# A change to a kernel

A Trainium2 kernel in raw Bass. Each change is traced through the code before it is run; then its result is given, and at the end why.

## The inputs

From the reference program:

~~~python
kernel_name = 'mk_gnn_resnorm_d4_gnn_r32_20a787'
~~~

The reference program's inputs, by name, type and shape:

~~~text
x: float32 [6250, 64]
src: int32 [100000]
dst: int32 [100000]
edge_attr_32: float32 [100000, 32]
edge_type_2: int32 [100000]
L0_gnn_relation_emb: float32 [2, 64]
L0_gnn_att_w: float32 [128, 1]
L0_gnn_att_b: float32 [1]
L0_gnn_W_w: float32 [64, 64]
L0_gnn_W_b: float32 [64]
L1_gnn_W_std: float32 [64, 64]
L1_gnn_a_src_std: float32 [64]
L1_gnn_a_dst_std: float32 [64]
L1_gnn_b_std: float32 [64]
L1_gnn_W_skip: float32 [128, 64]
L1_gnn_a_src_skip: float32 [64]
L1_gnn_a_dst_skip: float32 [64]
L1_gnn_b_skip: float32 [64]
L2_gnn_Wq: float32 [64, 64]
L2_gnn_bq: float32 [64]
L2_gnn_Wk: float32 [64, 64]
L2_gnn_bk: float32 [64]
L2_gnn_Wf: float32 [64, 64]
L2_gnn_bf: float32 [64]
L3_gnn_Wq: float32 [3, 64, 64]
L3_gnn_Wk: float32 [3, 64, 64]
L3_gnn_Wv: float32 [3, 64, 64]
L3_gnn_Wo: float32 [3, 64, 64]
L3_gnn_We: float32 [3, 32, 4]
L3_gnn_Wem: float32 [3, 160, 32]
L3_gnn_bem: float32 [3, 32]
L3_gnn_gn: float32 [3, 64]
L3_gnn_bn: float32 [3, 64]
L3_gnn_ge: float32 [3, 32]
L3_gnn_be: float32 [3, 32]
~~~

## The kernel

This version passes the check below. Parts that the changes do not touch are left out, as marked.

~~~python
from contextlib import ExitStack, contextmanager
import math
import numpy as np
import concourse.bass as bass
from concourse import mybir
F32 = mybir.dt.float32
I32 = mybir.dt.int32
BF16 = mybir.dt.bfloat16
F32R = mybir.dt.float32r
ALU = mybir.AluOpType
ACT = mybir.ActivationFunctionType
AX = mybir.AxisListType
P = 128
N, E, D, DE, NH = 6250, 100000, 64, 32, 4
C = -(-N // P)
NP = P * C
K = 28
CHUNKS = 28
KT = K * CHUNKS
# ... lines 20 to 22 left out
REP = 4
# ... lines 24 to 27 left out
class Link:
    def __init__(self, eng, sem, base=0):
        self.eng, self.sem, self.base, self.n = eng, sem, base, 0
    def __call__(self, ins):
        self.n += 1
        ins.then_inc(self.sem, 1)
        self.eng.wait_ge(self.sem, self.base + self.n)
# ... lines 35 to 71 left out
    def signals(self, names, pairs="", prefix=""):
# ... lines 73 to 75 left out
    def sbuf(self, name, shape, dtype=F32):
        return self.ctx.enter_context(scratch(self.nc, name, shape, dtype))
# ... lines 78 to 106 left out
def bc(ap, n):
    return ap.unsqueeze(len(ap.shape)).to_broadcast([*ap.shape, n])
def mid(ap, n):
    return ap.unsqueeze(1).to_broadcast([ap.shape[0], n, ap.shape[1]])
def flat(ap):
    return ap.rearrange("p a b -> p (a b)")
MASK_ROWS = 16
PE_COLS = 8
ADDED = K - PE_COLS
# ... lines 116 to 118 left out
COLUMN_RING = 2
NG = 7
KEY_W = KT // NG
# ... lines 122 to 132 left out
    return (work, later), (halves, dict(pairs=[P, 2, ADDED, P], hot_pe=[P, PE_COLS, P], heads=[P, 2, PE_COLS, D]))
# ... lines 134 to 137 left out
        halves, pairs = ph.shared("hots", *hots)
        later.update(pairs)
        later["b_rows"] = ph.sbuf("b_rows", [P, 2, K, D])[:]
        first, keys = ph.shared("keys", dict(turn=[P, KT], turned=[P, NG, P]), dict(keys=[P, K, P]))
# ... lines 142 to 144 left out
        later.update(sc_neg=ph.sbuf("sc_neg", [P, CHUNKS, PE_COLS])[:], sc_c=ph.sbuf("sc_c", [P, CHUNKS, PE_COLS])[:],
                     sc_s=ph.sbuf("sc_s", [P, CHUNKS, PE_COLS])[:], sc_rel=ph.sbuf("sc_rel", [P, CHUNKS, PE_COLS])[:])
        banks = ph.psum("banks", [P, 8, 512])[:]
        g.key = ph.sbuf("key", [P, KT])
        g.ones = ph.sbuf("ones", [P, P])
        g.before, g.after = ph.sbuf("before", [P, P]), ph.sbuf("after", [P, P])
        ph.now = ph.block(drained=False)
# ... lines 152 to 159 left out
    b_rows, turn, turned, sc_neg, sc_c, sc_s, sc_rel = (later[n] for n in "b_rows turn turned sc_neg sc_c sc_s sc_rel".split())
# ... lines 161 to 174 left out
    zeros = ph.sbuf("zeros", [P, 1568])
# ... lines 176 to 241 left out
        gp.iota(kpos, [[1, KT]], base=0, channel_multiplier=KT).then_inc(s["pool_link"], 1)
# ... lines 243 to 249 left out
        link = Link(v, s["dve_link"])
# ... lines 251 to 310 left out
        for part, ids in enumerate((hi_f, lo_f)):
# ... lines 312 to 397 left out
    KG = [(k, k + 4) for k in range(0, ADDED, 4)]
# ... lines 399 to 405 left out
    b_rows, pairs, earlier, sums, prod, keys = (tiles[n] for n in "b_rows pairs earlier sums prod keys".split())
    found_d, member_c, member_s, xa, hot_pe, heads = (
        tiles[n] for n in "found_d member_c member_s xa hot_pe heads".split())
    sc_neg, sc_c, sc_s, sc_rel = (tiles[n] for n in "sc_neg sc_c sc_s sc_rel".split())
    b_f = ph.sbuf("b_f", [P, 2, D, K])
# ... lines 411 to 419 left out
    dot = ph.sbuf("dot", [P, C])
    prime = ph.sbuf("prime", [1, 2 * REP])
    found = ph.sbuf("found", [P, PE_COLS])
# ... lines 423 to 436 left out
    LINKS = 11
# ... lines 438 to 582 left out
        def add_column(q0, i, end=False):
# ... lines 584 to 617 left out
        act.sem_inc(s["b_turned"], 1)
# ... lines 619 to 696 left out
        gp.wait_ge(s["x_spread"], 16 * C)
GC = C // NG
# ... lines 699 to 708 stand in the diff
SET = C // SETS
RING = 6
# ... lines 711 to 717 stand in the diff
    R = D + 2 * H
    TW = {"gat": D + 2, "dot": 2 * D, "multi": 2 * D + DE if update else 2 * D}[kind]
    BW = {"gat": 1, "dot": D, "multi": D + DE if update else D}[kind]
    EW = DE if kind == "multi" else 1
    tiles = dict(b_f=[P, 2, BW, K], values=[P, 2, R, K], state=[P, K, R], e_rows=[P, 2, K, EW],
# ... lines 723 to 731 stand in the diff
    return dict(rows=[P, 2, K, TW]), tiles
class Picks:
    def __init__(self, nc, g, ph, kind, ahead, cols=None):
# ... lines 735 to 741 stand in the diff
            self.hot = ph.sbuf("hot", [P, 2, X // 2, SETS, P], F32R)
            self.pair = ph.sbuf("pair", [P, 2, SETS, KF, SET], F32R)
        else:
            self.hot = ph.sbuf("hot", [P, 2, X, SETS, P], F32R)
            self.pair = g.pair
# ... lines 747 to 753 stand in the diff
    act.wait_ge(pk.s["keys_loaded"], 16 * n)
    for j in range(SETS):
        last = nc.scalar.activation(pk.hot[:, place, :, j, :], pk.keys[:], ACT.Abs,
                                    bias=g.row[:, j * SET:j * SET + 1], scale=-1.0)
    last.then_inc(pk.s["hot_link"], 1)
def one_hots_end(nc, act, pk, n, place):
    X = pk.X
    act.wait_ge(pk.s["hot_link"], n)
    for i0, i1 in ((0, X // 2), (X // 2, X)):
        part = pk.hot[:, place, i0:i1].rearrange("p x s e -> p (x s e)")
        last = nc.scalar.activation(part, part, ACT.Relu, bias=1.0, scale=-1.0)
    last.then_inc(pk.s["hot_made"], 1)
def half_hots(nc, g, act, pk, n, m, first=False):
    if not first:
        act.wait_ge(pk.s["cols_done"], pk.X * (n - 2) + 2 * (m + 1))
    act.wait_ge(pk.s["keys_loaded"], 16 * n)
    for j in range(SETS):
        last = nc.scalar.activation(pk.hot[:, m, :, j, :], pk.keys[:, 2 * m:2 * m + 2, :], ACT.Abs,
                                    bias=g.row[:, j * SET:j * SET + 1], scale=-1.0)
# ... lines 773 to 778 stand in the diff
    link(nc.vector.tensor_scalar(heads.bitcast(I32), part.bitcast(I32), HIGH, None, ALU.bitwise_and))
    nc.vector.tensor_copy(pk.pair[:, 0, j].rearrange("p w c -> p c w"), heads)
    nc.vector.tensor_tensor(pk.pair[:, 1, j].rearrange("p w c -> p c w"), part, heads,
                            ALU.subtract).then_inc(pk.s["pairs_made"], 1)
    v.wait_ge(pk.s["pairs_made"], j + 1)
# ... lines 784 to 786 left out
def edges(nc, g, ph, banks, rows, tiles, ready, kind, pk=None, a=None, update=False, clear=None, ahead=0, cols=None):
    H = NH if kind == "multi" else 1
    FZ = D + H
    R = FZ + H
# ... lines 791 to 795 left out
    BW = spread.shape[1]
    seed0 = D + 1 if kind == "gat" else 0
    states = g.d_e72 if kind == "multi" else g.d_e66
    multi = kind == "multi"
    EW = DE if multi else 1
    G4 = K // 4
    HALVES = ((0, 4), (4, G4))
    wide_rows = kind != "gat"
    MR = SPREAD_ROWS if wide_rows else 1
# ... lines 805 to 812 stand in the diff
        SCANS = [(f, min(f + FR, FZ), 0) for f in range(0, FZ, FR)]
    FA = SCANS[len(SCANS) // 2 - 1][1]
    X = pk.X if pk else 0
    EARLY = X // 2
    KG = K - X
    s = ph.signals("pool_steps sp_steps we_read state_init dve_link logits_done exps_done loaded e_turned e_copied "
# ... lines 819 to 833 stand in the diff
    given = ph.sbuf("given", [P, FZ])
    carry = ph.sbuf("carry", [P, D]) if kind != "gat" else None
# ... lines 836 to 839 left out
    stat = ph.sbuf("stat", [P, 2, K])
# ... lines 841 to 858 stand in the diff
    ps_eT, ps_em, ps_both, ps_same, ps_w, ps_keep = (
        banks[:, 0], banks[:, 1:3], banks[:, 1:4], banks[:, 5, 256:], banks[:, 5], banks[:, 6:8])
    if kind == "gat":
# ... lines 862 to 865 left out
    weights = ps_w[:, 0:H * K].rearrange("p (h k) -> p h k", k=K)
    keep_z = ps_w[:, H * K:2 * H * K].rearrange("p (h k) -> p h k", k=K)
# ... lines 868 to 876 stand in the diff
    block = ph.now
    def pairs(eng, body):
        with eng.Fori(0, LOOPS - 1 if X else LOOPS) as t:
            for b in range(2):
                body(t, b, True)
        if X:
            for b in range(2):
                body(LOOPS - 1, b, False)
    @block.sync
    def _(sp):
        if multi:
            sp.dma_start(w_cat[:], a["w_cat"]).then_inc(s["loaded"], 16)
            if not update:
# ... lines 890 to 896 stand in the diff
            sp.wait_ge(s["zeros_set"], 1)
        sp.wait_ge(ready["spread_done"], 16 * C)
        if update:
            sp.dma_start(em_rows[:, 0], edge_rows(g.d_em)[:, 0:K, :]).then_inc(s["em_loaded"][0], 16)
        for c in range(2):
            if c:
                sp.wait_ge(s["b_turned"], c)
            sp.dma_start(b_rows[:], edge_rows(spread)[:, c * K:c * K + K, :]).then_inc(s["b_loaded"], 16)
        def one(t, b, more):
            chunk = 2 * t + b
            cols = bass.ds(chunk * K, K)
            if multi:
# ... lines 909 to 911 left out
                sp.dma_start(e_rows[:, b], edge_rows(g.d_edge)[:, cols, :]).then_inc(s["e_loaded"][b], 16)
            sp.wait_ge(s["b_turned"], chunk + 2)
            sp.dma_start(b_rows[:], edge_rows_after(spread, 2 * K)[:, cols, :]).then_inc(s["b_loaded"], 16)
            if update:
                sp.sem_inc(s["sp_steps"], 1)
                sp.wait_ge(s["norm_filled"], chunk + 1)
# ... lines 918 to 924 stand in the diff
                    sp.wait_ge(picks["hot_made"], chunk + AH + 3)
                    sp.dma_start(keys, step_keys(g, X, chunk + AH + 4 + AT)).then_inc(picks["keys_loaded"], 16)
            if clear is not None:
                sp.dma_start(edge_rows(clear)[:, cols, :], mid(zeros[:], K)).then_inc(s["e_stored"][b], 16)
# ... lines 929 to 934 left out
        if update:
            sp.wait_ge(s["em_loaded"][0], 16 * (CHUNKS + 1))
# ... lines 937 to 940 left out
    def _(gp):
# ... lines 942 to 951 left out
        with gp.Fori(1 if X else 0, LOOPS) as t:
            for b in range(2):
                gather(t, b, KG)
        gp.wait_ge(ready["spread_done"], 16 * C)
# ... lines 956 to 961 stand in the diff
            for half, (q0, q1) in enumerate(HALVES):
                act.wait_ge(s["e_turned"], 2 * n + half + 1)
                nc.scalar.copy(flat(e_T[:, q0:q1, :]), ps_eT[:, 0:(q1 - q0) * P]).then_inc(s["e_copied"], 1)
        def widen_mask(start):
# ... lines 966 to 978 stand in the diff
            act.wait_ge(s["em_copied"], chunk + 2)
            act.dma_start(edge_rows(g.d_em)[:, cols, :], em_out[:]).then_inc(s["em_stored"][0], 16)
        def turn_b(chunk, b):
# ... lines 982 to 988 stand in the diff
            if update:
# ... lines 990 to 995 stand in the diff
        for b in range(2):
# ... lines 997 to 1002 stand in the diff
            if dot and (more or b == 0):
                half_hots(nc, g, act, pk, chunk + 2, 1)
            if multi and not update:
                turn_e(chunk)
            if update:
# ... lines 1008 to 1010 left out
                nc.scalar.activation(sq[:], norm, ACT.Square).then_inc(s["squared"], 1)
# ... lines 1012 to 1015 left out
                act.dma_start(edge_rows(g.d_edge)[:, cols, :], e_rows[:, b]).then_inc(s["e_stored"][b], 16)
            if wide_rows:
                act.wait_ge(s["q_done"], chunk + 1)
# ... lines 1019 to 1025 stand in the diff
            if multi:
                nc.scalar.activation(keep_z[:, :, 1:], factors[:, 0, :, 1:], ACT.Exp)
            nc.scalar.activation(first_f[:], factors[:, 0, :, 0], ACT.Exp).then_inc(s["exps_done"], 1)
            for h in range(H):
                wide = nc.scalar.activation(keep[:, h * FR:(h + 1) * FR, 1:], mid(factors[:, 0, h, 1:], FR), ACT.Exp)
# ... lines 1031 to 1037 stand in the diff
            else:
                act.wait_ge(s["spread_done"], (PARTS + 1) * (chunk + 1) + 1)
            if update:
# ... lines 1041 to 1046 left out
            nc.scalar.copy(state[:, :, FA:], values[:, b, FA:, :].rearrange("p f k -> p k f")).then_inc(s["states_turned"], 1)
            act.wait_ge(s["states_turned"], chunk + 3)
# ... lines 1049 to 1054 stand in the diff
        act.wait_ge(s["stored"], 16 * (CHUNKS + 1))
        for b in range(2):
            if update:
                act.wait_ge(s["e_stored"][b], 16 * (LOOPS + 1))
        if multi:
            act.wait_ge(s["em_stored"][0], 16 * (CHUNKS + 1))
    @block.tensor
    def _(pe):
        def columns(n, place, first=False):
            pe.wait_ge(picks["hot_made"], n)
            for i in range(X):
# ... lines 1066 to 1070 left out
                for j in range(SETS):
                    for part in range(2):
                        mm = nc.tensor.matmul(ps_cols[i], hot[:, place, i, j, :], flat(g.pair[:, part, j]),
                                              start=(j, part) == (0, 0), stop=(j, part) == (SETS - 1, 1))
                mm.then_inc(picks["cols_done"], 1)
        def wide_columns(n, first=False):
            for i in range(X):
                pe.wait_ge(picks["hot_made"], 2 * (n - 1) + i // 2 + 1)
                if not first or i >= 2:
                    pe.wait_ge(picks["cols_taken"], X * (n - 1) + i - 1)
                for h in range(2):
                    for j in range(SETS):
                        for part in range(2):
                            mm = nc.tensor.matmul(ps_cols[i][:, h], hot[:, i // 2, i % 2, j, :],
# ... lines 1085 to 1091 stand in the diff
                for b in range(2):
                    wide_columns(2 * t + b + 2)
            wide_columns(CHUNKS)
            pe.wait_ge(picks["cols_taken"], X * CHUNKS)
        elif X:
            pe.wait_ge(picks["pairs_made"], SETS)
# ... lines 1098 to 1103 left out
        def join_tails():
            pe.wait_ge(s["tails_wide"], 1)
            if multi:
                pe.wait_ge(s["em_copied"], CHUNKS + 1)
            nc.tensor.transpose(ps_t[0:FZ, 0:P], g.tail[:, 0:FZ], g.ident[:])
            nc.tensor.transpose(ps_t[0:FZ, P:2 * P], wide[:], g.ident[:]).then_inc(s["tails_turned"], 1)
            pe.wait_ge(s["tails_joined"], 1)
            nc.tensor.transpose(ps_b[:, 0:FZ], sm[:, 0:P], g.ident[0:FZ, 0:FZ])
            nc.tensor.transpose(ps_b[:, FZ:2 * FZ], mx[:, 0:P], g.ident[0:FZ, 0:FZ]).then_inc(s["tails_given"], 1)
        if not multi:
            join_tails()
            return
        pe.wait_ge(s["loaded"], 16 * (2 if update else 1))
        def turn(n, b):
            for half, (q0, q1) in enumerate(HALVES):
                if half:
                    pe.wait_ge(s["e_copied"], 2 * n + 1)
                for q in range(q0, q1):
                    mm = nc.tensor.transpose(ps_eT[:, (q - q0) * P:(q - q0 + 1) * P],
                                             e_columns(b, q), g.ident[:])
                mm.then_inc(s["e_turned"], 1)
        def sums(chunk, b, round_):
            pe.wait_ge(s["em_copied"], chunk + 1)
# ... lines 1127 to 1131 left out
            for i, (q0, q1) in enumerate(HALVES):
                mm = nc.tensor.matmul(ps_em[:, i, 0:(q1 - q0) * P], g.ident[:], em_rows[:, 0, 4 * q0:4 * q1, :],
                                      start=False, stop=False)
            mm.then_inc(s["norm_filled"], 1)
            pe.wait_ge(s["gathered"][b], 16 * KG * (round_ + 1))
            for i, (q0, q1) in enumerate(HALVES):
# ... lines 1138 to 1143 stand in the diff
                if update:
                    sums(chunk, b, t)
                    pe.wait_ge(s["e_ready"][b], t + 1)
                else:
                    pe.wait_ge(s["e_loaded"][b], 16 * (t + 1))
                turn(chunk, b)
                pe.wait_ge(s["em_copied"], chunk + 1)
                for i, q0, q1 in THIRDS:
                    for q in range(q0, q1):
                        if q % 4 == 0:
                            pe.wait_ge(s["e_copied"], 2 * chunk + q // 4 + 1)
                        mm = nc.tensor.matmul(ps_both[:, i, (q - q0) * (16 + P):(q - q0 + 1) * (16 + P)], e_T[:, q, :], w_cat[:],
# ... lines 1156 to 1162 stand in the diff
            if i == 0:
                link(nc.vector.tensor_tensor(member[:], mid(g.iota[:, 0:SET], X),
                                             bc(g.in_set[:, n + AT - 1, PICKED - X:], SET), ALU.is_equal))
            v.wait_ge(picks["cols_done"], X * (n - 1) + i + 1)
            nc.vector.tensor_tensor(found.rearrange("p (h w) c -> p h w c", h=2),
                                    ps_cols[i].rearrange("p h (w c) -> p h w c", c=SET),
                                    member[:, i].unsqueeze(1).unsqueeze(1).to_broadcast([P, 2, HALF, SET]),
# ... lines 1170 to 1175 stand in the diff
                                             ALU.is_equal))
            for i in range(i0, i1):
                v.wait_ge(picks["cols_done"], X * (n - 1) + i + 1)
                nc.vector.tensor_tensor(found[:, i - i0], ps_cols[i].rearrange("p (w c) -> p w c", c=SET),
                                        mid(member[:, i], TW), ALU.mult).then_inc(picks["cols_taken"], 1)
            v.wait_ge(picks["cols_taken"], X * (n - 1) + i1)
# ... lines 1182 to 1185 left out
            v.sem_inc(s["rows_used"][b], 1)
        if dot:
# ... lines 1188 to 1194 stand in the diff
            nc.vector.memset(zeros[:], 0.0).then_inc(s["zeros_set"], 1)
        nc.vector.memset(maxima[:], -BIG)
        nc.vector.memset(values[:, 1], 0.0)
# ... lines 1198 to 1205 left out
        v.sem_inc(s["em_copied"], 1)
# ... lines 1207 to 1209 left out
        def spread_value(chunk, b, start, before):
            v.wait_ge(s["b_turned"], chunk + 1)
            first = b_f[:, b, :, 0]
# ... lines 1213 to 1215 left out
            part = flat(b_f[:, b])
# ... lines 1217 to 1226 left out
        def spread_q(b, i):
            for f0 in range(0, HEAD_ROWS, MR):
                last = nc.vector.tensor_tensor_scan(ps_q[:, f0 * K:(f0 + MR) * K], ps_same[:, 0:MR * K],
# ... lines 1230 to 1237 left out
        def first_em(chunk, b, before):
            v.wait_ge(s["b_turned"], chunk + 1)
            first = b_f[:, b, D:, 0]
            nc.vector.scalar_tensor_tensor(first, before, g.same[:, bass.ds(chunk * K, 1)], first,
                                           ALU.mult, ALU.add).then_inc(s["em_first"], 1)
        def spread_em(chunk, b):
            v.wait_ge(s["em_first"], chunk + 1)
            v.wait_ge(s["mask_ready"], chunk + 1)
            for f0 in range(D, BW, MR):
# ... lines 1247 to 1253 stand in the diff
                take(n, 0, at, 0, EARLY, link)
                take(n, 0, at, EARLY, X, link)
            take(AH + 1, 0, KG, 0, EARLY, link)
            v.wait_ge(ready["spread_done"], 16 * C)
            v.wait_ge(ready["seeded"], 16)
        if wide_rows:
            nc.vector.tensor_copy(carry[:], g.seed[:, 0:D]).then_inc(s["carried"], 1)
        else:
            spread_value(0, 0, 0, g.seed[:, seed0:seed0 + BW])
# ... lines 1263 to 1269 stand in the diff
            link = Link(v, s["dve_link"], chunk * LINKS)
            G, B, V = rows[:, b], b_f[:, b].rearrange("p f k -> p k f"), values[:, b]
# ... lines 1272 to 1280 left out
            v.wait_ge(s["gathered"][b], 16 * (KG * (t + 1) - (X * AH if X and b == 0 else 0)))
# ... lines 1282 to 1327 left out
            if multi:
                v.wait_ge(s["we_ready"], chunk + 1)
# ... lines 1330 to 1332 left out
            for h in range(H):
                last = nc.vector.tensor_tensor_scan(maxima[:, h, 1:], cut_c, logits[:, h], maxima[:, h, 0:1],
# ... lines 1335 to 1337 left out
            link(nc.vector.tensor_tensor(factors[:, 0], maxima[:, :, 0:K], mid(cut_c, H), ALU.add))
            nc.vector.tensor_tensor(factors[:, 0], factors[:, 0], maxima[:, :, 1:], ALU.subtract).then_inc(s["logits_done"], 1)
            v.wait_ge(s["logits_done"], chunk + 1)
# ... lines 1341 to 1347 stand in the diff
            nc.vector.tensor_tensor(V[:, 0:D, :].rearrange("p (h d) k -> p h d k", h=H),
                                    G[:, :, v0:v0 + D].rearrange("p k (h d) -> p h d k", h=H),
                                    weights.unsqueeze(2).to_broadcast([P, H, HF, K]),
# ... lines 1351 to 1356 stand in the diff
            nc.vector.tensor_tensor(given[:, 0:D].rearrange("p (h d) -> p h d", h=H),
                                    before[:, 0:D].rearrange("p (h d) -> p h d", h=H),
# ... lines 1359 to 1366 left out
            for f0, f1, m in SCANS:
                last = nc.vector.tensor_tensor_scan(flat(V[:, f0:f1, :]), flat(keep[:, m:m + f1 - f0, :]),
                                                    flat(V[:, f0:f1, :]), 0.0, ALU.mult, ALU.add)
                if f1 == FA:
                    last.then_inc(s["states_half"], 1)
            last.then_inc(s["states_done"], 1)
            v.wait_ge(s["states_done"], chunk + 1)
# ... lines 1374 to 1380 stand in the diff
        nc.vector.memset(mx[:, 0:1], -BIG)
        nc.vector.memset(sm[:, 0:1], 0.0)
        nc.vector.tensor_copy(g.tail[:, 0:R], values[:, 1, :, K - 1])
        widen_maxima(nc, wide, values[:, 1, FZ:R, K - 1], D, H).then_inc(s["tails_wide"], 1)
        link = Link(v, s["join_link"])
# ... lines 1386 to 1397 left out
PART_BUFS = 2
TURNS = ((0, 4), (4, GC))
assert C == NG * GC and GC <= 8
def node_tiles(kind, width=D, extra=False, w_o=None, out_w=0, out=None, lent=False, **_):
    R = D + 2 * (NH if kind == "multi" else 1)
    summing = kind == "sum"
    tiles = dict(agg=[P, C, D], part=[P, PART_BUFS if summing else 1, 2, REP, GC * D if summing else 1],
                 st=[P, C, 1 if summing else R], own=[P, 1 if summing else GC, D], tmp=[P, GC, D + 2])
    if lent:
        tiles.update(tmp=[P, GC, KF], out=[P, C, out_w - KF], kf=[P, KF_RING, GC, KF])
# ... lines 1408 to 1413 left out
def nodes(nc, g, ph, banks, turned, tiles, kind, rows=None, bias=None, gelu=False, renew=False, w_o=None, h_norm=None, copy=None,
# ... lines 1415 to 1417 left out
    H = NH if kind == "multi" else 1
    FZ = D + H
    R = FZ + H
    states = g.d_e72 if kind == "multi" else g.d_e66
    gat, multi, summing = kind == "gat", kind == "multi", kind == "sum"
# ... lines 1423 to 1447 left out
    part, st, own, heads = (tiles[n] for n in "part st own tmp".split())
# ... lines 1449 to 1453 left out
    both = ph.sbuf("both", [P, FZ])
    merged = ph.sbuf("merged", [P, R])
    bias_sb = ph.sbuf("bias", [P, D])
    gs = ph.sbuf("gs", [P, 2, D])
# ... lines 1458 to 1521 left out
    def _(v):
        link = Link(v, s["dve_link"])
# ... lines 1524 to 1583 left out
        def normalise(j, n=0):
# ... lines 1585 to 1606 left out
            last = nc.vector.tensor_tensor(target, target, bc(stat[:, 1], D), ALU.mult)
            if multi and n == 0:
                link(last)
                link(nc.vector.tensor_tensor(target, target, mid(gs[:, 0], GC), ALU.mult))
                last = nc.vector.tensor_tensor(target, target, mid(gs[:, 1], GC), ALU.add)
# ... lines 1612 to 1615 left out
        def split(j):
            v.wait_ge(s["result_copied"], NB * (j + 1))
            part = kf[:, j % KF_RING] if lent else g.proj[:, slice(*groups[j]), :]
            split_set(nc, g, v, pk, j, heads, part)
        late = 1 if norm else 0
        finish(0)
        for j in range(NG):
            if mix and j + 1 < NG:
                finish(j + 1)
            if norm:
                for n in range(norms):
# ... lines 1627 to 1633 stand in the diff
                split(j)
    def turned_rows(step, j):
        return (agg, agg_T, D) if step == "mix" else (rows, rows_T, width)
    @block.scalar
    def _(act):
        if not summing:
# ... lines 1640 to 1645 stand in the diff
                return
            one_hots(nc, g, act, pk, 1, 1, True)
# ... lines 1648 to 1650 left out
        def functions(j):
            cols = slice(*groups[j])
            if gat:
                act.wait_ge(s["shifted"], j + 1)
                nc.scalar.activation(flat(share[:]), flat(share[:]), ACT.Exp).then_inc(s["exp_done"], 1)
# ... lines 1656 to 1661 left out
        def copy_turned(step, j):
            _, turned_T, w = turned_rows(step, j)
# ... lines 1664 to 1760 left out
    return dict(s, copied=NB * NG)
def layer(nc, g, node, edge=None):
    with phase(nc) as ph:
        turned, rows = ph.shared("turned", *[f for f, _ in (node_tiles(**node), edge_tiles(**edge) if edge else ({}, {}))])
# ... lines 1765 to 1771 stand in the diff
class Graph:
    pass
def build(nc, a, out):
    g = Graph()
    with ExitStack() as ctx:
# ... lines 1777 to 1782 left out
        g.ident, g.iota = sb("ident", [P, P]), sb("iota", [P, P])
        g.pcol = sb("pcol", [P, 1])
        g.row = sb("row", [P, C])
        g.same, g.cut = sb("same", [P, KT + 2 * K]), sb("cut", [P, KT])
        g.src = sb("src", [P, KT + 2 * K], I32)
        g.in_set = sb("in_set", [P, STEPS, PICKED])
# ... lines 1789 to 1792 left out
        g.seed, g.tail = sb("seed", [P, 96]), sb("tail", [P, 72])
# ... lines 1794 to 1800 left out
        g.d_q64, g.d_q96 = dram("d_q64", [NP, 64]), dram("d_q96", [NP, 96])
# ... lines 1802 to 1806 left out
        def w_edges(i):
            return {k: a[k][i] for k in ("w_cat", "e_norm")}
        with scratch(nc, "proj", [P, C, D + 2]) as proj:
          g.proj = proj
          with scratch(nc, "pair", [P, 2, SETS, D + 2, SET], F32R) as pair:
            g.pair = pair
            gat = dict(out=proj, out_w=D + 2, from_sbuf=True, tables=[(g.d_t66, 0, D + 2)],
# ... lines 1814 to 1818 left out
            layer(nc, g, dict(kind="gat", rows=g.xh, bias=a["b_std"], gelu=True, width=2 * D,
                              **dict(gat, weights=g.gat_w[:, 0, :])), dict(kind="gat", clear=g.d_b96, ahead=2))
# ... lines 1821 to 1829 stand in the diff
                              spread=(g.d_b96, 160, 256), seed=(g.d_q96, 96)),
                  dict(kind="multi", a=w_edges(i + 1), update=True))
        layer(nc, g, dict(kind="multi", w_o=a["w_o"][2], h_norm=a["h_norm"][2], store=out))
# ... lines 1833 to 1861 left out
    l3_w0 = np.zeros((D + 1, 192), f)
# ... lines 1863 to 1894 left out
~~~

## The check

Each version is built for the chip and then run in the instruction-level simulator with its race detector on. The run must end, and the outputs must be finite and agree with the reference within bounds. A version can fail by a data race, a semaphore race, a deadlock, NaN or inf, wrong values, a read of memory that it has not written, or a refusal by the build. The simulator fills memory that was never written with NaN and refuses most reads of bytes that still belong to an earlier tile.

## Change 1, to the kernel above

~~~diff
--- before.py
+++ after.py
@@ -699,10 +699,12 @@
 GROUPS = [(j * GC, (j + 1) * GC) for j in range(NG)]
 COLS = {"gat": 8, "dot": 4}
 FIRST_COLS = 7
+MULTI_COLS = 3
 PICKED = max(COLS.values())
 HALF = D
 KF = 2 * D
 KF_RING = 3
+HOT_RING = 2
 AHEAD = 2
 STEPS = AHEAD + CHUNKS
 SETS = 7
@@ -711,7 +713,7 @@
 KEYS = (STEPS + 1) * PICKED
 KEY_TURNS = [(r, min(r + P, KEYS)) for r in range(0, KEYS, P)]
 assert SETS * SET == C
-def edge_tiles(kind, update=False, clear=None, **_):
+def edge_tiles(kind, update=False, clear=None, cols=None, **_):
     X = COLS.get(kind, 0)
     multi_kind = kind == "multi"
     H = NH if multi_kind else 1
@@ -723,9 +725,12 @@
                  e_T=[P, K // 4 if kind == "multi" else 1, P], sq=[P, K, EW],
                  zeros=[P, 96])
     tiles.update(mx=[D + H, P + 1], sm=[D + H, P + 1], fac=[D + H, 2, P])
-    if kind == "multi":
+    if cols and multi_kind:
+        del tiles["sq"], tiles["zeros"]
+        tiles.update(em_out=[P, K, EW], prod=[P, K, D])
+    elif kind == "multi":
         tiles.update(em_rows=[P, 1, K, EW], em_out=[P, K, EW])
-    if kind != "dot":
+    if kind != "dot" and not (cols and multi_kind):
         tiles.update(b_rows=[P, K, BW], prod=[P, K, D if multi_kind else 1])
     if kind == "gat":
         tiles.update(found=[P, X // 2, TW, SET])
@@ -735,7 +740,14 @@
         X = self.X = cols or COLS[kind]
         self.ahead, self.first = ahead, AHEAD - ahead
         self.wide = kind == "dot"
+        self.ring = kind == "multi"
         self.s = ph.signals("hot_link hot_made keys_loaded cols_done cols_taken pair_link pairs_made", prefix="pick_")
+        if self.ring:
+            self.keys = g.h[:, K:K + 2 * X, :].rearrange("p (x a) e -> p x a e", a=2)
+            self.member = g.h[:, K + 2 * X:K + 3 * X, 0:SET]
+            self.hot = ph.sbuf("hot", [P, HOT_RING, SETS, P], F32R)
+            self.pair = ph.sbuf("pair", [P, 2, SETS, KF, SET], F32R)
+            return
         self.keys = ph.sbuf("keys", [P, X, P])
         self.member = ph.sbuf("member", [P, X, SET])
         if self.wide:
@@ -747,7 +759,10 @@
 def step_keys(g, X, step):
     return g.d_key[bass.ds(((step - 1) * PICKED + PICKED - X) * P, X * P)].partition_broadcast(P)
 def load_first_keys(nc, g, sp, pk):
-    sp.dma_start(pk.keys[:], step_keys(g, pk.X, pk.first + 1)).then_inc(pk.s["keys_loaded"], 16)
+    keys = step_keys(g, pk.X, pk.first + 1)
+    if pk.ring:
+        keys = keys.rearrange("p (x a e) -> p x a e", a=2, e=P // 2)
+    sp.dma_start(pk.keys[:], keys).then_inc(pk.s["keys_loaded"], 16)
 def one_hots(nc, g, act, pk, n, place, first=False):
     if not first:
         act.wait_ge(pk.s["cols_done"], pk.X * (n - 2))
@@ -773,6 +788,18 @@
     last.then_inc(pk.s["hot_link"], 1)
     act.wait_ge(pk.s["hot_link"], 2 * (n - 1) + m + 1)
     part = pk.hot[:, m].rearrange("p x s e -> p (x s e)")
+    nc.scalar.activation(part, part, ACT.Relu, bias=1.0, scale=-1.0).then_inc(pk.s["hot_made"], 1)
+def column_hot(nc, g, act, pk, n, i, slot, first=False):
+    q = pk.X * (n - 1) + i
+    if not first:
+        act.wait_ge(pk.s["cols_done"], 2 * (q - 1))
+    act.wait_ge(pk.s["keys_loaded"], 16 * n)
+    for j in range(SETS):
+        last = nc.scalar.activation(pk.hot[:, slot, j, :].rearrange("p (a e) -> p a e", a=2), pk.keys[:, i], ACT.Abs,
+                                    bias=g.row[:, j * SET:j * SET + 1], scale=-1.0)
+    last.then_inc(pk.s["hot_link"], 1)
+    act.wait_ge(pk.s["hot_link"], q + 1)
+    part = pk.hot[:, slot].rearrange("p s e -> p (s e)")
     nc.scalar.activation(part, part, ACT.Relu, bias=1.0, scale=-1.0).then_inc(pk.s["hot_made"], 1)
 def split_set(nc, g, v, pk, j, heads, part):
     link = Link(v, pk.s["pair_link"], j)
@@ -805,8 +832,9 @@
     PARTS = 1
     HEAD_ROWS = D // NH
     HF = D // H
+    ring = multi and pk is not None
     if multi:
-        FR = HF // 2
+        FR = HF // 4 if ring else HF // 2
         SCANS = [(h * HF + f, h * HF + f + FR, h * FR) for h in range(H) for f in range(0, HF, FR)]
     else:
         FR = FZ // 2 + 1 if wide_rows else FZ // 4 + 1
@@ -819,15 +847,19 @@
                    "we_product we_ready em_copied norm_filled pre_ready gelu_done centred squared var_ready rooted tail_saved "
                    "b_loaded b_turned spread_done mask_ready q_first q_done carried em_first em_spread factors_wide states_done states_turned zeros_set "
                    "states_half tails_wide tails_turned join_link tails_shifted tails_exp tails_joined tails_given stored "
-                   "first_link",
+                   "first_link h_kept",
                    "idx_ready e_loaded gathered rows_used e_ready e_stored em_loaded em_stored", "edge_")
     rows = rows["rows"]
-    b_f, values, state, e_rows, e_T, sq, zeros = (tiles[n] for n in "b_f values state e_rows e_T sq zeros".split())
+    b_f, values, state, e_rows, e_T = (tiles[n] for n in "b_f values state e_rows e_T".split())
+    sq, zeros = (None, None) if ring else (tiles["sq"], tiles["zeros"])
     dot = kind == "dot"
     if dot:
         b_rows = g.h[:, 0:K, :]
         lent = views(flat(g.proj[:]), dict(prod=[P, K, D], found=[P, KF, SET]))
         prod, found = lent["prod"], lent["found"]
+    elif ring:
+        b_rows, prod = g.h[:, 0:K, :], tiles["prod"]
+        found = flat(prod)[:, 0:HALF * SET].rearrange("p (w c) -> p w c", c=SET)
     else:
         b_rows, prod = tiles["b_rows"], tiles["prod"]
     idx = ph.sbuf("idx", [P, 2, K], I32)
@@ -841,18 +873,20 @@
     if multi:
         w_cat = ph.sbuf("w_cat", [P, 16 + P])
         we_rows = ph.sbuf("we_rows", [P, K, NH])
-        gs = ph.sbuf("gs", [P, 2, DE])
+        gs = ph.sbuf("gs", [P, 2, DE]) if update else None
     prime = ph.sbuf("prime", [1, 5])
     wide = ph.sbuf("tail_maxima", [P, FZ])
     mx, sm, fac = (tiles[n] for n in "mx sm fac".split())
     if X:
         picks, keys, hot, member = pk.s, pk.keys[:], pk.hot, pk.member
-        if not dot:
+        if kind == "gat":
             found = tiles["found"]
         HB = 2 if dot else 1
         AH, AT = pk.ahead, pk.first
         if dot:
             ps_cols = [banks[:, 2 * (i % 2):2 * (i % 2) + 2, 0:SET * HALF] for i in range(X)]
+        elif ring:
+            ps_half = [banks[:, i, 0:SET * HALF] for i in (3, 7)]
         else:
             bank_of = [i if i < RING else i - RING // 2 - 1 for i in range(X)]
             ps_cols = [banks[:, i, 0:SET * TW] for i in bank_of]
@@ -868,9 +902,11 @@
     keep = flat(ps_keep)[:, 0:(H * FR if multi else FR) * K].rearrange("p (f k) -> p f k", k=K)
     ps_t, ps_b = banks[:, 3, 0:2 * P], banks[:, 3, 2 * P:2 * P + 2 * FZ]
     THIRDS = [(i, q, min(q + 3, G4)) for i, q in enumerate(range(0, G4, 3))]
+    ps_logits = banks[:, 2, 3 * P:3 * P + 16 * G4]
     def product(i, q0, q1):
         return ps_both[:, i, 0:(q1 - q0) * (16 + P)].rearrange("p (q x) -> p q x", x=16 + P)
-    em_rows, em_out = (tiles[n] for n in ("em_rows", "em_out")) if multi else (None, None)
+    em_rows = tiles["em_rows"] if multi and not ring else None
+    em_out = tiles["em_out"] if multi else None
     norm = ps_em.rearrange("p a x -> p (a x)")[:, 0:K * DE].rearrange("p (k f) -> p k f", f=DE)
     def e_columns(b, q):
         return e_rows[:, b, 4 * q:4 * q + 4, :].rearrange("p k f -> p (k f)")
@@ -890,7 +926,11 @@
                 sp.dma_start(g.d_em[EP:EP + K, :], g.d_edge[0:K, :]).then_inc(s["em_stored"][1], 16)
             if update:
                 sp.dma_start(gs[:], a["e_norm"].partition_broadcast(P)).then_inc(s["loaded"], 16)
-        for n in range(2, 2 if not X else 3 if dot else AH + 4):
+        if ring:
+            sp.wait_ge(picks["hot_made"], X)
+            sp.dma_start(keys, step_keys(g, X, 2 + AT).rearrange("p (x a e) -> p x a e", a=2, e=P // 2)
+                         ).then_inc(picks["keys_loaded"], 16)
+        for n in range(2, 2 if not X or ring else 3 if dot else AH + 4):
             sp.wait_ge(picks["hot_made"], HB * (n - 1))
             sp.dma_start(keys, step_keys(g, X, n + AT)).then_inc(picks["keys_loaded"], 16)
         if clear is not None:
@@ -918,7 +958,11 @@
                 sp.dma_start(em_rows[:, 0], edge_rows_after(g.d_em, K)[:, cols, :]).then_inc(s["em_loaded"][0], 16)
             if X and more:
                 sp.sem_inc(s["sp_steps"], 1)
-                if dot:
+                if ring:
+                    sp.wait_ge(picks["hot_made"], X * (chunk + 2))
+                    sp.dma_start(keys, step_keys(g, X, chunk + 3 + AT).rearrange("p (x a e) -> p x a e", a=2, e=P // 2)
+                                 ).then_inc(picks["keys_loaded"], 16)
+                elif dot:
                     sp.wait_ge(picks["hot_made"], 2 * (chunk + 2))
                     sp.dma_start(keys, step_keys(g, X, chunk + 3 + AT)).then_inc(picks["keys_loaded"], 16)
                 else:
@@ -956,6 +1000,11 @@
         gp.wait_ge(ready["seeded"], 16)
         gp.wait_ge(s["gathered"][0], 16 * (KG * LOOPS - (X * AH if X else 0)))
         gp.wait_ge(s["gathered"][1], 16 * KG * LOOPS)
+        if ring:
+            gp.wait_ge(s["b_turned"], CHUNKS + 2)
+            gp.wait_ge(picks["cols_taken"], 2 * X * CHUNKS)
+            nc.gpsimd.tensor_copy(g.h, g.x).then_inc(s["h_kept"], 1)
+            gp.wait_ge(s["h_kept"], 1)
     @block.scalar
     def _(act):
         def turn_e(n):
@@ -966,13 +1015,18 @@
             nc.scalar.copy(same_w[:, :, 1:], mid(g.same[:, bass.ds(start + 1, K - 1)], MR)).then_inc(s["mask_ready"], 1)
         def copy_logits(chunk):
             act.wait_ge(s["we_product"], chunk + 1)
+            if ring:
+                nc.scalar.copy(flat(we_rows[:]), ps_logits).then_inc(s["we_ready"], 1)
+                return
             for i, q0, q1 in THIRDS:
                 cp = nc.scalar.copy(we_rows[:, 4 * q0:4 * q1, :].rearrange("p (q k) h -> p q (k h)", k=4),
                                     product(i, q0, q1)[:, :, 0:16])
             cp.then_inc(s["we_ready"], 1)
         def save_product(chunk, cols):
             act.wait_ge(s["em_stored"][0], 16 * (chunk + 1))
-            for i, q0, q1 in THIRDS:
+            for i, (q0, q1) in enumerate(HALVES if ring else ()):
+                cp = nc.scalar.copy(flat(em_out[:, 4 * q0:4 * q1, :]), ps_em[:, i, 0:(q1 - q0) * P])
+            for i, q0, q1 in THIRDS if not ring else ():
                 cp = nc.scalar.copy(em_out[:, 4 * q0:4 * q1, :].rearrange("p (q k) f -> p q k f", k=4),
                                     product(i, q0, q1)[:, :, 16:].rearrange("p q (k f) -> p q k f", k=4))
             cp.then_inc(s["em_copied"], 1)
@@ -982,7 +1036,7 @@
             act.wait_ge(s["b_loaded"], 16 * (chunk + 1))
             nc.scalar.copy(b_f[:, b], b_rows[:].rearrange("p k f -> p f k")).then_inc(s["b_turned"], 1)
         act.dma_start(prime[0:1, 0:1], g.d_x[0:1, 0:1]).then_inc(s["stored"], 16)
-        for n in range(2, AH + 3 if X and not dot else 2):
+        for n in range(2, AH + 3 if X and kind == "gat" else 2):
             one_hots(nc, g, act, pk, n, n % 2, n == 2)
             one_hots_end(nc, act, pk, n, n % 2)
         for b in range(2):
@@ -990,6 +1044,8 @@
                 act.dma_start(prime[0:1, 2 + b:3 + b], g.d_x[0:1, 0:1]).then_inc(s["e_stored"][b], 16)
         if multi:
             act.dma_start(prime[0:1, 4:5], g.d_x[0:1, 0:1]).then_inc(s["em_stored"][0], 16)
+        for i in range(HOT_RING, X if ring else 0):
+            column_hot(nc, g, act, pk, 1, i, i % HOT_RING)
         act.wait_ge(s["state_init"], 1)
         if wide_rows:
             widen_mask(0)
@@ -997,6 +1053,9 @@
             turn_b(b, b)
         if dot:
             half_hots(nc, g, act, pk, 2, 0)
+        if ring:
+            for i in range(HOT_RING):
+                column_hot(nc, g, act, pk, 2, i, (X + i) % HOT_RING)
         def one(t, b, more):
             chunk = 2 * t + b
             cols = bass.ds(chunk * K, K)
@@ -1019,7 +1078,7 @@
                 widen_mask((chunk + 1) * K)
             if multi:
                 copy_logits(chunk)
-            if X and not dot and more:
+            if kind == "gat" and more:
                 one_hots(nc, g, act, pk, chunk + AH + 3, (b + AH + 1) % 2)
             act.wait_ge(s["logits_done"], chunk + 1)
             nc.scalar.activation(weights, factors[:, 1], ACT.Exp)
@@ -1031,7 +1090,10 @@
             wide.then_inc(s["factors_wide"], 1)
             if multi:
                 save_product(chunk, cols)
-            if X and not dot and more:
+            if ring and (more or b == 0):
+                for i in range(HOT_RING, X):
+                    column_hot(nc, g, act, pk, chunk + 2, i, (X * (b + 1) + i) % HOT_RING)
+            if kind == "gat" and more:
                 one_hots_end(nc, act, pk, chunk + AH + 3, (b + AH + 1) % 2)
             if wide_rows:
                 act.wait_ge(s["q_done"], chunk + 1)
@@ -1049,6 +1111,9 @@
             act.dma_start(edge_rows(states)[:, cols, :], state[:]).then_inc(s["stored"], 16)
             if dot and more:
                 half_hots(nc, g, act, pk, chunk + 3, 0)
+            if ring and more:
+                for i in range(HOT_RING):
+                    column_hot(nc, g, act, pk, chunk + 3, i, (X * (b + 2) + i) % HOT_RING)
         pairs(act, one)
         act.wait_ge(s["tails_shifted"], 1)
         nc.scalar.activation(flat(fac[:]), flat(fac[:]), ACT.Exp).then_inc(s["tails_exp"], 1)
@@ -1085,7 +1150,23 @@
                                                   flat(pk.pair[:, part, j, h * HALF:(h + 1) * HALF, :]),
                                                   start=(j, part) == (0, 0), stop=(j, part) == (SETS - 1, 1))
                 mm.then_inc(picks["cols_done"], 1)
-        if dot:
+        def ring_columns(n, b, first=False):
+            for i in range(X):
+                q = X * (n - 1) + i
+                pe.wait_ge(picks["hot_made"], q + 1)
+                for h in range(2):
+                    if not first or i:
+                        pe.wait_ge(picks["cols_taken"], 2 * (q - 1) + h + 1)
+                    for j in range(SETS):
+                        for part in range(2):
+                            mm = nc.tensor.matmul(ps_half[h], hot[:, (X * b + i) % HOT_RING, j, :],
+                                                  flat(pk.pair[:, part, j, h * HALF:(h + 1) * HALF, :]),
+                                                  start=(j, part) == (0, 0), stop=(j, part) == (SETS - 1, 1))
+                    mm.then_inc(picks["cols_done"], 1)
+        if ring:
+            pe.wait_ge(picks["pairs_made"], SETS)
+            ring_columns(1, 0, True)
+        elif dot:
             pe.wait_ge(picks["pairs_made"], SETS)
             wide_columns(1, True)
             with pe.Fori(0, LOOPS - 1) as t:
@@ -1138,6 +1219,27 @@
                 mm = nc.tensor.matmul(ps_em[:, i, 0:(q1 - q0) * P], g.ident[:], rows[:, b, 4 * q0:4 * q1, 0:DE],
                                       start=False, stop=True)
             mm.then_inc(s["pre_ready"], 1)
+        def with_picks(t, b, more):
+            chunk = 2 * t + b
+            pe.wait_ge(s["e_loaded"][b], 16 * (t + 1))
+            turn(chunk, b)
+            pe.wait_ge(s["em_copied"], chunk + 1)
+            for i, (q0, q1) in enumerate(HALVES):
+                for q in range(q0, q1):
+                    if q % 4 == 0:
+                        pe.wait_ge(s["e_copied"], 2 * chunk + q // 4 + 1)
+                    nc.tensor.matmul(ps_em[:, i, (q - q0) * P:(q - q0 + 1) * P], e_T[:, q, :], w_cat[:, 16:],
+                                     start=True, stop=True)
+                    mm = nc.tensor.matmul(ps_logits[:, 16 * q:16 * q + 16], e_T[:, q, :], w_cat[:, 0:16],
+                                          start=True, stop=True)
+            mm.then_inc(s["we_product"], 1)
+            if more or b == 0:
+                ring_columns(chunk + 2, b + 1)
+        if ring:
+            pairs(pe, with_picks)
+            pe.wait_ge(picks["cols_taken"], 2 * X * CHUNKS)
+            join_tails()
+            return
         with pe.Fori(0, LOOPS) as t:
             for b in range(2):
                 chunk = 2 * t + b
@@ -1156,7 +1258,7 @@
                                               start=True, stop=True)
                 mm.then_inc(s["we_product"], 1)
         join_tails()
-    LINKS = {"gat": 6, "dot": 12, "multi": 17 if update else 11}[kind] + (1 + X if dot else 3 if X else 0)
+    LINKS = {"gat": 6, "dot": 12, "multi": 17 if update else 11}[kind] + (1 + X if dot else 1 + 2 * X if ring else 3 if X else 0)
     @block.vector
     def _(v):
         def wide_take(n, buf, i, link):
@@ -1170,6 +1272,17 @@
                                     ALU.mult).then_inc(picks["cols_taken"], 1)
             v.wait_ge(picks["cols_taken"], X * (n - 1) + i + 1)
             link(nc.vector.tensor_reduce(rows[:, buf, KG + i, :], found, AX.X, ALU.add))
+        def ring_take(n, buf, i, link):
+            q = X * (n - 1) + i
+            if i == 0:
+                link(nc.vector.tensor_tensor(member, mid(g.iota[:, 0:SET], X),
+                                             bc(g.in_set[:, n + AT - 1, PICKED - X:], SET), ALU.is_equal))
+            for h in range(2):
+                v.wait_ge(picks["cols_done"], 2 * q + h + 1)
+                nc.vector.tensor_tensor(found, ps_half[h].rearrange("p (w c) -> p w c", c=SET),
+                                        mid(member[:, i], HALF), ALU.mult).then_inc(picks["cols_taken"], 1)
+                v.wait_ge(picks["cols_taken"], 2 * q + h + 1)
+                link(nc.vector.tensor_reduce(rows[:, buf, KG + i, h * HALF:(h + 1) * HALF], found, AX.X, ALU.add))
         def take(n, buf, at, i0, i1, link):
             if i0 == 0:
                 link(nc.vector.tensor_tensor(member[:], mid(g.iota[:, 0:SET], X), bc(g.in_set[:, n + AT - 1, PICKED - X:], SET),
@@ -1188,7 +1301,11 @@
             link = Link(v, s["first_link"])
             for i in range(X):
                 wide_take(1, 0, i, link)
-        if not X or dot:
+        if ring:
+            link = Link(v, s["first_link"])
+            for i in range(X):
+                ring_take(1, 0, i, link)
+        if not X or dot or ring:
             v.wait_ge(ready["spread_done"], 16 * C)
             v.wait_ge(ready["seeded"], 16)
         if clear is not None:
@@ -1247,7 +1364,7 @@
                 part = flat(b_f[:, b, f0:f0 + MR, :])
                 last = nc.vector.tensor_tensor_scan(part, ps_same[:, 0:MR * K], part, 0.0, ALU.mult, ALU.add)
             last.then_inc(s["em_spread"], 1)
-        if X and not dot:
+        if kind == "gat":
             link = Link(v, s["first_link"])
             for n in range(1, AH + 1):
                 at = KG - X * (AH + 1 - n)
@@ -1263,7 +1380,7 @@
         if update:
             first_em(0, 0, g.seed[:, D:BW])
             spread_em(0, 0)
-        if X and not dot:
+        if kind == "gat":
             take(AH + 1, 0, KG, EARLY, X, link)
         def one(t, b, more):
             chunk = 2 * t + b
@@ -1341,7 +1458,9 @@
             v.wait_ge(s["states_turned"], chunk + 1)
             nc.vector.tensor_copy(V[:, FZ:R, :], maxima[:, :, 1:])
             nc.vector.tensor_copy(maxima[:, :, 0:1], maxima[:, :, K:K + 1])
-            if X and not dot and (more or b == 0):
+            if ring and (more or b == 0):
+                ring_take(chunk + 2, 1 - b, 0, link)
+            if kind == "gat" and (more or b == 0):
                 take(chunk + AH + 2, 1 - b, KG, 0, EARLY, link)
             v.wait_ge(s["exps_done"], chunk + 1)
             nc.vector.tensor_copy(V[:, D:FZ, :], weights)
@@ -1351,6 +1470,8 @@
                                     ALU.mult).then_inc(s["rows_used"][b], 1)
             if dot and (more or b == 0):
                 wide_take(chunk + 2, 1 - b, 1, link)
+            if ring and (more or b == 0):
+                ring_take(chunk + 2, 1 - b, 1, link)
             if update:
                 spread_em(chunk + 1, 1 - b)
             before = values[:, 1 - b, 0:FZ, K - 1]
@@ -1374,7 +1495,10 @@
             if dot and (more or b == 0):
                 wide_take(chunk + 2, 1 - b, 2, link)
                 wide_take(chunk + 2, 1 - b, 3, link)
-            elif X and (more or b == 0):
+            elif ring and (more or b == 0):
+                for i in range(2, X):
+                    ring_take(chunk + 2, 1 - b, i, link)
+            elif kind == "gat" and (more or b == 0):
                 take(chunk + AH + 2, 1 - b, KG, EARLY, X, link)
             assert link.n == LINKS or not more, (kind, update, link.n)
         pairs(v, one)
@@ -1627,7 +1751,7 @@
                     normalise(j, n)
             if not mix and j + 1 < NG:
                 finish(j + 1)
-            if pk is not None and gat and j >= late:
+            if pk is not None and not summing and j >= late:
                 split(j - late)
         if pk is not None:
             for j in range(0 if summing else NG - late, NG):
@@ -1640,6 +1764,10 @@
             act.wait_ge(s["scanned"], 1)
             nc.scalar.activation(flat(fac2[:]), flat(fac2[:]), ACT.Exp).then_inc(s["tails_exp"], 1)
         def first_hots():
+            if pk.ring:
+                for i in range(HOT_RING):
+                    column_hot(nc, g, act, pk, 1, i, i, True)
+                return
             if pk.wide:
                 for m in range(2):
                     half_hots(nc, g, act, pk, 1, m, True)
@@ -1765,7 +1893,8 @@
         wide, chunk = ph.shared("wide", *[f for _, f in (node_tiles(**node), edge_tiles(**edge) if edge else ({}, {}))])
         banks = ph.psum("banks", [P, 8, 512])[:]
         ph.now = ph.block()
-        pk = Picks(nc, g, ph, edge["kind"], edge["ahead"], edge.get("cols")) if edge and edge["kind"] in COLS else None
+        pk = Picks(nc, g, ph, edge["kind"], edge["ahead"], edge.get("cols")
+                   ) if edge and (edge["kind"] in COLS or "cols" in edge) else None
         ready = nodes(nc, g, ph, banks, turned, wide, pk=pk, **node)
         if edge:
             edges(nc, g, ph, banks, rows, chunk, ready, pk=pk, **edge)
@@ -1821,9 +1950,9 @@
           layer(nc, g, dict(kind="gat", rows=g.x, bias=a["b_skip"], renew=True, lent=True, weights=a["l2_w"], extra=True,
                             out_w=3 * D, tables=[(g.d_t128, 0, 2 * D), (g.d_q64, 2 * D, 3 * D)],
                             spread=(g.d_b64, 2 * D, 3 * D), seed=(g.d_q64, D)), dict(kind="dot", a=a, ahead=0))
-        layer(nc, g, dict(kind="dot", rows=g.x, copy=g.h, weights=a["l3_w0"], extra=True, out_w=192,
+        layer(nc, g, dict(kind="dot", rows=g.x, lent=True, weights=a["l3_w0"], extra=True, out_w=192,
                           tables=[(g.d_t128, 0, 128), (g.d_q64, 128, 192)], spread=(g.d_b64, 128, 192),
-                          seed=(g.d_q64, D)), dict(kind="multi", a=w_edges(0)))
+                          seed=(g.d_q64, D)), dict(kind="multi", a=w_edges(0), ahead=0, cols=MULTI_COLS))
         with nc.Fori(0, 2) as i:
             layer(nc, g, dict(kind="multi", rows=g.h, w_o=a["w_o"][i], h_norm=a["h_norm"][i], weights=a["l3_w"][i + 1],
                               extra=True, out_w=256, tables=[(g.d_t160, 0, 160), (g.d_q96, 160, 256)],
~~~

### Trace

1. The hunks, in order.
   - Constants: `MULTI_COLS = 3`, `HOT_RING = 2`.
   - `edge_tiles`: with `cols`, multi drops `sq`, `zeros`, `em_rows`, `b_rows` and keeps `em_out`, `prod`.
   - `Picks`: `keys` and `member` go into `g.h` columns 28..36; new `hot` (2 slots) and `pair`.
   - `load_first_keys`: source reshaped. New `column_hot`.
   - `edges`: `ring`, `FR` 8 to 4, semaphore `h_kept`, `b_rows` in `g.h`, `found` in `prod`, `gs` only for update, `ps_half` = banks 3 and 7, `ps_logits` in bank 2.
   - Sync: key loads. Pool: final copy `g.x` to `g.h`. Scalar: logits, product copies, hots. Tensor: `ring_columns`, `with_picks`. Vector: `LINKS`, `ring_take`.
   - `nodes`: `split` for every non-summing kind; `first_hots` for the ring. `layer`: `pk` when `cols` is given. `build`: `copy=g.h` becomes `lent=True`.

2. Ring slots. Column q = 3(n-1)+i should use slot q%2. The nodes make q=0,1 in slots 0,1, and edges make q=2 in slot 0. The prologue for n=2 uses `(X + i) % HOT_RING`: q=3 in slot 1, q=4 in slot 0. In chunk 0, `(X * (b + 1) + i)` with i=2 gives 5%2=1 for q=5; at the end `(X * (b + 2) + i)` gives 0,1 for q=6,7. Chunk 1 gives 8%2=0 for q=8. One trip adds 6, which is even, so later trips repeat. Tensor reads `(X * b + i) % HOT_RING` with b passed as b+1, which agrees.

3. Slot reuse. `act.wait_ge(pk.s["cols_done"], 2 * (q - 1))` asks for two halves of columns 0..q-2, the previous user of the slot. For q=2 that is 2. Tensor waits for `hot_made >= q+1`. Slot reuse closes on those two waits.

4. Does the start deadlock? Scalar makes q=2 before `act.wait_ge(s["state_init"], 1)`, and needs only column 0. Vector takes columns 0..2 before it sets the state. Sync loads n=2 keys at `hot_made >= 3`. Scalar's q=3,4 need `keys_loaded` 32 and `cols_done` 4 and 6, all given by that first round. No cycle.

5. Does a middle chunk deadlock? In chunk 0, Tensor turns, multiplies, then starts q=3, needing `cols_taken` 5 and 6 (column 2 taken). Scalar's q=5 sits after `save_product` and needs `cols_done` 8, that is q=3. Tensor q=4 needs `cols_taken` 7, given by `ring_take(..., 0)`. Vector's take 1 comes after `exps_done`, which Scalar raises before q=5. Sync loads n=3 at `hot_made >= 6`; its earlier wait `b_turned >= chunk + 2` is met from the previous body. Scalar's q=6 then needs 48 on `keys_loaded` and `cols_done` 10. No wait points backwards.

6. Last trips. Chunk 25 loads n=28, step 30 = `STEPS`. Chunk 26 has `more` false and b=0, so the i=2 hot, `ring_columns(28, 1)` and the takes still run. Chunk 27 makes none. Final q=83 brings `cols_taken` to 168 = 2·3·28, the value that Tensor and Pool wait for.

7. PSUM banks. `keep` needs 4·4·28 = 448 words, so it ends inside bank 6 and bank 7 is free. `ps_em` half 1 uses 384 words of bank 2; `ps_logits` uses 384..495. Could the interleaved start flags spoil a sum? Every such matmul is start and stop, and the Trainium skill's PSUM page says that start clears written-bits, not data. Banks 1 and 2 are rewritten only after `em_copied >= chunk+1`. Vector reads one half while Tensor writes the other bank, guarded per half by `cols_taken`. `ps_t` in bank 3 comes after the wait for 168. No collision appears.

8. Logit and product layout. `we_rows` flat index is 4(4q+k)+h = 16q+4k+h, equal to `ps_logits[:, 16 * q:...]`. `em_out` per half is 128 words per q, equal to the product. Scans: `SCANS[7][1]` is 32, the same `FA` as before; head slices of `keep` are h·4..h·4+4, matching the Scalar fill. These agree.

9. `LINKS` gains 1+2X = 7: one membership link and six reductions. The scans are not linked, so the assertion holds.

10. `g.h` contents. Columns used by `b_rows`, `keys` and `member` are 0..27, 28..33 and 34..36, below C=49. Keys are [P,3,2,64], matching the reshaped 384-word source. Is the layer's result still in `g.h` afterwards? Pool waits `b_turned >= 30` (2 + 28 loads, all read) and `cols_taken >= 168` (last read of `member`, and of keys by way of the hots), then copies from `g.x`. That follows every writer of the scratch. The lines behind the old `copy=` are left out; a copy of `rows` is what its arguments indicate.

11. Is `found` written too early? `ring_take(1, ...)` writes `prod` before Vector waits `ready["spread_done"]`, and `prod` shares memory with node tiles still being stored. If the tiles are packed in listed order, edge tiles put it after `b_f` 14336, `values` 16128, `state` 8064, `e_rows` 7168, `e_T` 3584, `mx`, `sm` 516 each, `fac` 1024 and `em_out` 3584: offset 54920. Node tiles, without `agg`, add up to `part` 32, `st` 12936, `own` 1792, `tmp` 3584, `out` 12544, `kf` 10752 = 41640. So `found` starts 13280 bytes past `kf`. Further tiles from the omitted lines of `node_tiles` cannot be ruled out, but the printed tiles do not overlap.

12. Within the chunk, `found` shares `prod` with the logits on Vector alone among printed lines; each take ends in a linked reduction, and takes begin after `logits_done`.

13. Node side. `split(j)` waits `result_copied >= NB * (j + 1)`, takes its part from `kf` and writes `pair` of 128 by 7, which fits GC=SET=7. `g.proj` is gone at this indentation, but `lent` avoids it. The first ring matmul into banks 3 and 7 waits `pairs_made >= 7`, hence the last result copies.

14. Space. New are `pair` 50176 and `hot` 7168 bytes, against dropped tiles and no `proj`. The passing dot edge layer holds an equal `pair`, a `hot` of 14336, `keys` of 2048 and `proj` of 12936. The multi layer's extra `e_rows`, `e_T`, `em_out` and `prod` make 21504 bytes, much the same. The exact total cannot be formed.

15. Legality. `ps_half` matmuls move 448 columns, within a bank. Vector has one PSUM input in each take. Pool's copy touches SBUF only. `gs`, `sq`, `zeros` and `em_rows` are used in printed lines only under update or `clear`.

16. Forecast: a pass. The riskiest new access is the early write of `found`, closed by its offset 54920 above the end of `kf` at 41640; the other is the final copy over the scratch in `g.h`, closed by Pool's two waits before `nc.gpsimd.tensor_copy(g.h, g.x)`. What remains open is the SBUF total and the left-out node lines.

Verdict before the run: it passes the check (chance of passing: 75 in 100).

### Result

The version passed the check.

## Why change 1 passed

A near version failed with a data race:

~~~text
PsumBankConflict: PSUM bank conflict (core 0): Activation READ(banks_13170) and the earlier PE WRITE(banks_13170) both use PSUM bank 0, partitions 0-31, and nothing orders them: the earlier instruction is PE instruction #24954 and engine Activation is only synchronized with PE instructions through #24946.
Prior Instruction I-15005 :  PE Matmult out=[dt.float32@banks_13170_set+432:[[4096, 128], [1, 16]]] in=[dt.float32@w_cat_14079_set:[[144, 128], [1, 16]], dt.float32@wide_13169_set+11808:[[15522, 128], [1, 128]]] start_tensor_calc=True stop_tensor_calc=True tile_size=(128, 128) tile_position=(0, 0) 
[cut]
~~~

From that version to this one:

~~~diff
--- before.py
+++ after.py
@@ -903,7 +903,5 @@
     ps_t, ps_b = banks[:, 3, 0:2 * P], banks[:, 3, 2 * P:2 * P + 2 * FZ]
     THIRDS = [(i, q, min(q + 3, G4)) for i, q in enumerate(range(0, G4, 3))]
-    PARTS_E = [(q, min(q + 3, G4)) for q in range(0, G4, 3)] if ring else HALVES
-    NE = len(PARTS_E)
-    ps_logits = banks[:, 0, 3 * P:3 * P + 16 * G4]
+    ps_logits = banks[:, 2, 3 * P:3 * P + 16 * G4]
     def product(i, q0, q1):
         return ps_both[:, i, 0:(q1 - q0) * (16 + P)].rearrange("p (q x) -> p q x", x=16 + P)
@@ -1011,6 +1009,6 @@
     def _(act):
         def turn_e(n):
-            for part, (q0, q1) in enumerate(PARTS_E):
-                act.wait_ge(s["e_turned"], NE * n + part + 1)
+            for half, (q0, q1) in enumerate(HALVES):
+                act.wait_ge(s["e_turned"], 2 * n + half + 1)
                 nc.scalar.copy(flat(e_T[:, q0:q1, :]), ps_eT[:, 0:(q1 - q0) * P]).then_inc(s["e_copied"], 1)
         def widen_mask(start):
@@ -1199,7 +1197,7 @@
         pe.wait_ge(s["loaded"], 16 * (2 if update else 1))
         def turn(n, b):
-            for part, (q0, q1) in enumerate(PARTS_E):
-                if part:
-                    pe.wait_ge(s["e_copied"], NE * n + part)
+            for half, (q0, q1) in enumerate(HALVES):
+                if half:
+                    pe.wait_ge(s["e_copied"], 2 * n + 1)
                 for q in range(q0, q1):
                     mm = nc.tensor.transpose(ps_eT[:, (q - q0) * P:(q - q0 + 1) * P],
@@ -1229,6 +1227,6 @@
             for i, (q0, q1) in enumerate(HALVES):
                 for q in range(q0, q1):
-                    if q % 3 == 0:
-                        pe.wait_ge(s["e_copied"], NE * chunk + q // 3 + 1)
+                    if q % 4 == 0:
+                        pe.wait_ge(s["e_copied"], 2 * chunk + q // 4 + 1)
                     nc.tensor.matmul(ps_em[:, i, (q - q0) * P:(q - q0 + 1) * P], e_T[:, q, :], w_cat[:, 16:],
                                      start=True, stop=True)
~~~

The easiest place to break was the bank that holds the logits: `ps_logits = banks[:, 2, 3 * P:3 * P + 16 * G4]`. It shares bank 2 with the second half of `ps_em`. In the printed lines of the ring path, ScalarE reads bank 2 only in `copy_logits`, which waits for `we_product`, and in `save_product`. Tensor writes banks 1 and 2 again only after `pe.wait_ge(s["em_copied"], chunk + 1)`.

The near version put the logits in bank 0, beside `ps_eT`, and cut the transposes into three parts. Its wait for q = 3 was `NE * chunk + q // 3 + 1`, two copies. `turn` already needs those two before it transposes the third part. So Tensor could write logits while `turn_e` copied the third part out of bank 0.

The message names that write: 432 = 384 + 16·3, and 11808 is the word at which `e_T[:, 3, :]` starts. #24946 to #24954 is eight matmuls if only those are counted, exactly the product and logit pairs for q = 0 to 3. The Activation read is therefore likely the third copy.

The rule comes from the message and the PSUM page: two engines on one bank and quadrant need an order, even on disjoint columns.

The trace in hindsight. The forecast was right. Step 7 decided it, through the `em_copied` wait for banks 1 and 2. It did not set the logit writes against ScalarE's reads of `ps_eT` in bank 0, the pair that broke the near version; no logit write touches bank 0 here. 

Step 11 assumed packing in listed order. The message supports this for the near version's edge tiles: 11424 + 384 = 11808 words, and 13730 + 1792 = 15522 words of pitch.

The pass settles the SBUF total left open in step 14. On the chip: not run.

To carry over. When matmul results move into spare columns of a PSUM bank, list every other engine's access to that whole bank, and check that each write waits for the last such read, not just for the copy that feeds its own operand.
